# A change to a kernel

A Trainium2 kernel in Tile. Each change is traced through the code before it is run; then its result is given, and at the end why.

## The inputs

From the reference program:

~~~python
kernel_name = 'mk_adj_preln_d2_adj_512_771476'
def setup_inputs(seed: int = 0):
    np.random.seed(seed)
    _w = jnp.asarray
    def _rec_inputs():
        import jax
        import jax.numpy as jnp
        _gk = jax.random.key(seed)
        x = -0.0003929 + 0.9999 * jax.random.normal(jax.random.fold_in(_gk, 1), (64, 256, 512), jnp.float32)
        _a = jax.random.bernoulli(jax.random.fold_in(_gk, 2), 0.015625, (64, 256, 256))
        _a = jnp.logical_or(_a, jnp.eye(256, dtype=bool))
        _af = _a.astype(jnp.float32)
        _af = _af * jax.random.uniform(jax.random.fold_in(_gk, 3), (64, 256, 256), jnp.float32, 0.05, 1)
        adj = _af
        return x, adj
    x, adj = _rec_inputs()
    def _L0_gnn_setup():
        import jax, jax.numpy as jnp
        import numpy as np
        EPS = 1e-06
        key = jax.random.key(seed)
        k1, k2, k3 = jax.random.split(key, 3)
        B, N, F, O = (8, 4096, 512, 512)
        x = jax.random.normal(k1, (B, N, F), dtype=jnp.float32)
        adj = jax.random.uniform(k2, (B, N, N), dtype=jnp.float32)
        W = jax.random.normal(k3, (O, 2 * F), dtype=jnp.float32) * (1.0 / np.sqrt(2 * F))
        return {'x': x, 'adj': adj, 'W': W}
    _L0_gnn_all = _L0_gnn_setup()
    _L0_gnn_in = {k: v for k, v in _L0_gnn_all.items() if k in ('W', )}
    del _L0_gnn_all
    def _L1_gnn_setup():
        import jax, jax.numpy as jnp
        import numpy as np
        B, N, DIN, DOUT, K = (4, 2048, 512, 512, 3)
        key = jax.random.key(seed)
        ks = jax.random.split(key, 8)
        X = jax.random.normal(ks[0], (B, N, DIN), dtype=jnp.float32)
        A = jax.random.uniform(ks[1], (B, N, N), dtype=jnp.float32)
        Wv = jax.random.normal(ks[2], (DIN, DOUT), dtype=jnp.float32) * 0.02
        bv = jax.random.normal(ks[3], (DOUT,), dtype=jnp.float32) * 0.02
        aw = jax.random.normal(ks[4], (2 * DOUT, 1), dtype=jnp.float32) * 0.05
        ab = jax.random.normal(ks[5], (1,), dtype=jnp.float32) * 0.05
        Wk = jax.random.normal(ks[6], (K, DIN, DOUT), dtype=jnp.float32) * 0.02
        bk = jax.random.normal(ks[7], (K, DOUT), dtype=jnp.float32) * 0.02
        return {'X': X, 'A': A, 'Wv': Wv, 'bv': bv, 'aw': aw, 'ab': ab, 'Wk': Wk, 'bk': bk}
    _L1_gnn_all = _L1_gnn_setup()
    _L1_gnn_in = {k: v for k, v in _L1_gnn_all.items() if k in ('Wv', 'bv', 'aw', 'ab', 'Wk', 'bk', )}
    del _L1_gnn_all
    return {
        "x": x,
        "adj": adj,
        "L0_gnn_W": _L0_gnn_in["W"],
        "L1_gnn_Wv": _L1_gnn_in["Wv"],
        "L1_gnn_bv": _L1_gnn_in["bv"],
        "L1_gnn_aw": _L1_gnn_in["aw"],
        "L1_gnn_ab": _L1_gnn_in["ab"],
        "L1_gnn_Wk": _L1_gnn_in["Wk"],
        "L1_gnn_bk": _L1_gnn_in["bk"],
    }
~~~

## The kernel

This version passes the check below.

~~~python
from contextlib import ExitStack
import concourse.bass as bass
import concourse.tile as tile
from concourse import mybir
from concourse.masks import make_identity
from concourse._compat import with_exitstack
FP = mybir.dt.float32
BF = mybir.dt.bfloat16
AF = mybir.ActivationFunctionType
ALU = mybir.AluOpType
AX = mybir.AxisListType
P = 128
Q = 32
LN_EPS = 1e-5
DEG_EPS = 1e-6
SUM_EPS = 1e-12
SLOPE = 0.2
def bcast(ap, offset, n):
    return bass.AP(tensor=ap.tensor, offset=ap.offset + offset, ap=[[0, P], [1, n]])
@with_exitstack
def gnn_two_layers(ctx: ExitStack, tc: tile.TileContext, x, adj, w0, wv, bv, aw, ab, wk, bk, out):
    nc = tc.nc
    G, N, F = x.shape
    NC, FC, NW = N // P, F // P, wk.shape[0]
    assert N == NC * P and F == FC * P == 512 and NC == 2 and NW == 3
    half = F // 2
    HW = half + 2
    const = ctx.enter_context(tc.tile_pool(name="const", bufs=1))
    loads = ctx.enter_context(tc.tile_pool(name="loads", bufs=3))
    early = ctx.enter_context(tc.tile_pool(name="early", bufs=2))
    small = ctx.enter_context(tc.tile_pool(name="small", bufs=4))
    dram = ctx.enter_context(tc.tile_pool(name="dram", bufs=2, space=bass.MemoryType.DRAM))
    X, A = {}, {}
    def load(g, what):
        if what is X:
            X[g] = loads.tile([P, NC, F], FP, name="x")
            nc.sync.dma_start(X[g], x[g].rearrange("(c p) f -> p c f", p=P))
        else:
            A[g] = loads.tile([P, NC, N], FP, name="a", bufs=4)
            nc.sync.dma_start(A[g], adj[g].rearrange("(c p) j -> p c j", p=P))
    names = ("b11", "b21", "b22", "t1", "t2", "t3", "t4")
    def forms(name, width):
        return {k: const.tile([P, FC // 2, width], FP, name=f"{name}_{k}") for k in names}
    B0, B1, B2 = forms("l0", F), forms("l1", F), forms("l1s", HW)
    bk_sb = const.tile([P, F], FP, name="bk_sb")
    c0 = const.tile([P, 1], FP, name="c0")
    ident = const.tile([P, P], FP, name="ident")
    mhalf = const.tile([P, NC], FP, name="mhalf")
    zero = const.tile([P, F], BF, name="zero")
    def combine(b, b12):
        nc.vector.tensor_sub(b["t1"], b12, b["b11"])
        yield
        nc.vector.tensor_sub(b["t2"], b["b22"], b["t1"])
        yield
        nc.vector.tensor_sub(b["t3"], b["b22"], b12)
        yield
        nc.vector.tensor_sub(b["t4"], b["b21"], b["t2"])
        yield
    def weights_l0(w0_sb, sp, spp):
        b12 = sp.tile([P, FC // 2, F], FP, name="l0_b12")
        for oc in range(FC):
            for side in range(2):
                pt = spp.tile([P, FC, P], FP, name="tr")
                for k in range(FC):
                    kc = side * FC + k
                    nc.tensor.transpose(pt[:, k, :], w0_sb[oc][:, kc * P : (kc + 1) * P], ident)
                put = nc.scalar.copy if side else nc.vector.tensor_copy
                for kh, to in enumerate((b12, B0["b22"]) if side else (B0["b11"], B0["b21"])):
                    put(to[:, :, oc * P : (oc + 1) * P], pt[:, 2 * kh : 2 * kh + 2, :])
        for _ in combine(B0, b12):
            pass
    def flipped_on_pe(src, width, pool, spp, name):
        t = pool.tile([P, width // P, P, NC], FP, name=name, bufs=1)
        for c in range(NC):
            pt = spp.tile([P, FC, P], FP, name="tr")
            for k in range(width // P):
                nc.tensor.transpose(pt[:, k, :], src[:, c, k * P : (k + 1) * P], ident)
            (nc.scalar.copy if c else nc.vector.tensor_copy)(t[:, :, :, c], pt[:, : width // P, :])
        return t
    def weights_l1():
        aw_sb, *wv_sb, b12 = (work.tile([P, 2, F], FP, name=n, bufs=3 if n == "x1" else 1) for n in ("x1", "u", "o", "q1"))
        b12s = work.tile([P, NC, 2, HW], FP, name="e", bufs=2).rearrange("p c s w -> p (c s) w")[:, : FC // 2, :]
        scr, bv_sb = (work.tile([P, F], FP, name=n) for n in ("z0", "z1"))
        biases = [work.tile([P, F], FP, name=n) for n in ("m16_1", "m167_1", "tt")]
        vc = small.tile([P, 2, FC], FP, name="vc", bufs=1)
        cc = small.tile([P, 2], FP, name="cc", bufs=1)
        ab_sb = small.tile([P, 1], FP, name="ab_sb", bufs=1)
        src = [wk[k].rearrange("(h c p) o -> h p c o", p=P, h=2) for k in range(NW)]
        nc.sync.dma_start(aw_sb.rearrange("p s f -> p (s f)"), bcast(aw, 0, 2 * F))
        for h in range(2):
            nc.sync.dma_start(wv_sb[h], wv.rearrange("(h c p) o -> h p c o", p=P, h=2)[h])
        yield
        halves = ((b12s, 0, 1), (B2["b22"], 1, 1), (B2["b11"], 0, 0), (B2["b21"], 1, 0))
        for to, kh, col in halves:
            nc.sync.dma_start(to[:, :, :half], src[0][kh][:, :, col * half : (col + 1) * half])
            nc.gpsimd.memset(to[:, :, half + 1], 0.0)
        yield
        for to, k, kh in ((b12, 2, 0), (B1["b22"], 2, 1), (B1["b11"], 1, 0), (B1["b21"], 1, 1)):
            nc.sync.dma_start(to, src[k][kh])
        yield
        for c in range(FC):
            for s in range(2):
                nc.vector.scalar_tensor_tensor(scr, wv_sb[c // 2][:, c % 2, :], 1.0, aw_sb[:, s, :], op0=ALU.mult,
                                               op1=ALU.mult, accum_out=vc[:, s, c : c + 1])
            yield
        for to, kh, col in halves:
            nc.vector.tensor_copy(to[:, :, half], vc[:, col, 2 * kh : 2 * kh + 2])
        yield
        yield from combine(B2, b12s)
        nc.sync.dma_start(bv_sb, bcast(bv, 0, F))
        nc.sync.dma_start(ab_sb, bcast(ab, 0, 1))
        for k in range(NW):
            nc.sync.dma_start(biases[k], bcast(bk, k * F, F))
        yield
        for s in range(2):
            nc.vector.scalar_tensor_tensor(scr, bv_sb, 1.0, aw_sb[:, s, :], op0=ALU.mult, op1=ALU.mult,
                                           accum_out=cc[:, s : s + 1])
        nc.vector.scalar_tensor_tensor(c0, cc[:, 0:1], cc[:, 1:2], ab_sb, op0=ALU.add, op1=ALU.add)
        yield
        yield from combine(B1, b12)
        nc.vector.tensor_add(bk_sb, biases[0], biases[1])
        nc.vector.tensor_add(bk_sb, bk_sb, biases[2])
        yield
    def norm_relu(src, to):
        stats = small.tile([P, NC, 6], FP, name="stats")
        mv = small.tile([P, NC, 2], FP, name="mv")
        for c in range(NC):
            nc.vector.bn_stats(stats[:, c, :], src[:, c, :])
            nc.vector.bn_aggr(mv[:, c, :], stats[:, c, :])
            if c == 0:
                yield
        ve = small.tile([P, NC], FP, name="ve")
        nc.gpsimd.tensor_scalar(ve, mv[:, :, 1], LN_EPS, None, op0=ALU.add)
        rstd = small.tile([P, NC], FP, name="rstd")
        nc.gpsimd.tensor_tensor(rstd, ve, mhalf, op=ALU.pow)
        yield
        nmr = small.tile([P, NC], FP, name="nmr")
        nc.vector.scalar_tensor_tensor(nmr, mv[:, :, 0], -1.0, rstd, op0=ALU.mult, op1=ALU.mult)
        for c in range(NC):
            nc.scalar.activation(to[:, c, :], src[:, c, :], AF.Relu, bias=nmr[:, c : c + 1],
                                 scale=rstd[:, c : c + 1])
            yield
    class Flip:
        def __init__(self, width, name):
            self.width, self.name = width, name
            self.turned = early.tile([P, width // Q, Q, NC], FP, name=f"turned{width}", bufs=2 if width == N else 1)
            self.d = dram.tile([width, P // Q, Q * NC], FP, name="d" + name)
        def turn(self, src, c=slice(None)):
            nc.vector.transpose(self.turned.rearrange("p b r c -> p c b r")[:, c],
                                src.rearrange("p c (b s) -> p c b s", s=Q)[:, c])
        def put(self):
            for q in range(P // Q):
                nc.sync.dma_start(self.d[:, q, :].rearrange("(b s) m -> s b m", s=Q),
                                  self.turned[q * Q : (q + 1) * Q].rearrange("p b r c -> p b (r c)"))
        def get(self, pool, bufs=1):
            t = pool.tile([P, self.width // P, P, NC], FP, name=self.name, bufs=bufs)
            nc.sync.dma_start(t.rearrange("p k n c -> p k (n c)"),
                              self.d.rearrange("(k p) q m -> p k (q m)", p=P))
            return t
    def blocks(ht, pool, name, bufs=1):
        a11, a12, a21, a22 = (ht[:, 2 * k : 2 * k + 2, :, c] for c in range(2) for k in range(2))
        s1, s2, s3, s4 = (pool.tile([P, 2, P], FP, name=f"{name}_s{i}", bufs=bufs) for i in range(1, 5))
        nc.gpsimd.tensor_add(s1, a21, a22)
        nc.gpsimd.tensor_sub(s2, s1, a11)
        nc.gpsimd.tensor_sub(s3, a11, a21)
        nc.gpsimd.tensor_sub(s4, a12, s2)
        return a11, a12, a22, s1, s2, s3, s4
    def matmul(ps, lhs, rhs, start, stop):
        nc.tensor.matmul(ps, lhs, rhs, start=start, stop=stop, skip_group_check=True)
    def seven(a, b, banks, width, name, c12, c22, c11=None, c21=None):
        a11, a12, a22, s1, s2, s3, s4 = a
        p, r, d = (bank[:, :width] for bank in banks)
        def add(ps, lhs, rhs, start=False):
            for k in range(FC // 2):
                matmul(ps, lhs[:, k, :], rhs[:, k, :], start and k == 0, k == FC // 2 - 1)
        add(p, a11, b["b11"], True)
        nc.scalar.copy(r, p)
        yield
        add(p, s2, b["t2"])
        nc.scalar.copy(d, p)
        m16 = work.tile([P, width], FP, name=f"m16_{name}")
        nc.scalar.copy(m16, p)
        yield
        add(r, a12, b["b21"])
        if c11 is not None:
            nc.scalar.copy(c11, r)
        yield
        add(d, s3, b["t3"])
        m167 = work.tile([P, width], FP, name=f"m167_{name}")
        nc.scalar.copy(m167, d)
        yield
        add(p, s1, b["t1"], True)
        nc.vector.tensor_add(c22, p, m167)
        yield
        add(d, a22, b["t4"])
        if c21 is not None:
            nc.scalar.copy(c21, d)
        yield
        add(p, s4, b["b22"])
        nc.vector.tensor_add(c12, p, m16)
        yield
    def spread(accs, lt, rhs):
        for k in reversed(range(NC)):
            for c in range(NC):
                matmul(accs[c], lt[:, k, :, c], rhs[:, k, :], False, k == 0)
            yield
    H0T, ANT, X1, H1T, E, TT, Q1, SJI = ({} for _ in range(8))
    def scaled(a):
        deg = small.tile([P, NC], FP, name="deg")
        nc.vector.tensor_reduce(deg, a, AX.X, ALU.add)
        rdeg = small.tile([P, NC], FP, name="rdeg")
        nc.vector.tensor_scalar_max(deg, deg, DEG_EPS)
        nc.vector.reciprocal(rdeg, deg)
        an = early.tile([P, NC, N], FP, name="an", bufs=2)
        for c in range(NC):
            nc.scalar.mul(an[:, c, :], a[:, c, :], rdeg[:, c : c + 1])
        return an
    def prepare(g):
        h = early.tile([P, NC, F], FP, name="h", bufs=1)
        yield from norm_relu(X[g], h)
        flip = Flip(F, "h0t")
        flip.turn(h, 0)
        yield
        flip.turn(h, 1)
        flip.put()
        yield
        an = scaled(A[g])
        yield
        flip_a = Flip(N, "ant")
        flip_a.turn(an)
        flip_a.put()
        yield
        ht = flip.get(early)
        yield
        H0T[g] = blocks(ht, early, "h0t")
        yield
        ANT[g] = flip_a.get(early)
        yield
    def layer0(g):
        q = work.tile([P, NC, F], FP, name="q0")
        yield from seven(H0T.pop(g), B0, banks0, F, "0", q[:, 0, :], q[:, 1, :])
        steps = spread(banks0[1:], ANT.pop(g), q)
        next(steps)
        yield
        next(steps)
        x, x1 = X.pop(g), work.tile([P, NC, F], FP, name="x1", bufs=3)
        for c in range(NC):
            nc.vector.scalar_tensor_tensor(x1[:, c, :], banks0[1 + c], 0.0, x[:, c, :], op0=ALU.max, op1=ALU.add)
        X1[g] = x1
        yield
    def turn1(g):
        h = early.tile([P, NC, F], FP, name="h", bufs=1)
        yield from norm_relu(X1[g], h)
        flip = Flip(F, "h1t")
        flip.turn(h, 0)
        yield
        flip.turn(h, 1)
        flip.put()
        yield
        ht = flip.get(work, 2)
        yield
        H1T[g] = blocks(ht, work, "h1t", 2)
        yield
    def own(g):
        e = E[g] = work.tile([P, NC, 2, HW], FP, name="e", bufs=2)
        yield from seven(H1T[g], B2, [banks0[0]] + banks2, HW, "s", e[:, 0, 1, :], e[:, 1, 1, :],
                         e[:, 0, 0, :], e[:, 1, 0, :])
        sj = small.tile([P, NC], FP, name="sj")
        nc.vector.tensor_copy(sj, e[:, :, 0, half])
        si = small.tile([P, 2, NC], FP, name="si")
        nc.vector.tensor_scalar(si[:, 0, :], e[:, :, 1, half], c0, None, op0=ALU.add)
        nc.vector.tensor_scalar(si[:, 1, :], si[:, 0, :], SLOPE, None, op0=ALU.mult)
        SJI[g] = sj, si
        yield
    def transition(g):
        sj, si = SJI.pop(g)
        d = dram.tile([P, NC], FP, name="ds")
        nc.sync.dma_start(d, sj)
        yield
        row = work.tile([P, P, NC], FP, name="row")
        nc.sync.dma_start(row.rearrange("p n c -> p (n c)"),
                          d.rearrange("p c -> (p c)").rearrange("(o n) -> o n", o=1).to_broadcast([P, N]))
        yield
        z = [work.tile([P, NC, N], FP, name=f"z{i}") for i in range(2)]
        for i, scale in enumerate((1.0, SLOPE)):
            for c in range(NC):
                nc.scalar.activation(z[i][:, c, :].rearrange("p (c n) -> p c n", c=NC),
                                     row.rearrange("p n c -> p c n"), AF.Exp, bias=si[:, i, c : c + 1], scale=scale)
            yield
        nc.vector.tensor_max(z[0], z[0], z[1])
        yield
        tot = small.tile([P, NC], FP, name="tot")
        for c in range(NC):
            nc.vector.scalar_tensor_tensor(z[1][:, c, :], z[0][:, c, :], 1.0, A[g][:, c, :], op0=ALU.mult,
                                           op1=ALU.mult, accum_out=tot[:, c : c + 1])
        del A[g]
        yield
        rtot = small.tile([P, NC], FP, name="rtot")
        nc.vector.tensor_scalar(tot, tot, SUM_EPS, None, op0=ALU.add)
        nc.vector.reciprocal(rtot, tot)
        t = early.tile([P, NC, N], FP, name="an", bufs=2)
        for c in range(NC):
            nc.scalar.mul(t[:, c, :], z[1][:, c, :], rtot[:, c : c + 1])
        yield
        flip = Flip(N, "tt")
        flip.turn(t)
        flip.put()
        yield
        TT[g] = flip.get(work)
        yield
    def pair(g):
        q = Q1[g] = work.tile([P, NC, F], FP, name="q1")
        yield from seven(H1T.pop(g), B1, banks1, F, "1", q[:, 0, :], q[:, 1, :])
    def twice(g):
        e, tt, x1, q = E.pop(g), TT.pop(g), X1.pop(g), Q1.pop(g)
        def seed(c):
            nc.vector.tensor_add(banks1[c].rearrange("p (s f) -> p s f", s=2), e[:, c, :, :half],
                                 bk_sb.rearrange("p (s f) -> p s f", s=2))
        u = work.tile([P, NC, F], FP, name="u")
        steps = spread(banks1[1:], tt, q)
        seed(0)
        next(steps)
        yield
        next(steps)
        for c in range(NC):
            nc.scalar.copy(u[:, c, :], banks1[1 + c])
        yield
        seed(1)
        yield
        o = work.tile([P, NC, F], FP, name="o")
        for c in range(NC):
            for k in range(NC):
                matmul(banks1[c], tt[:, k, :, c], u[:, k, :], False, k == NC - 1)
            nc.vector.scalar_tensor_tensor(o[:, c, :], banks1[c], 0.0, x1[:, c, :], op0=ALU.max, op1=ALU.add)
            yield
        nc.sync.dma_start(out[g].rearrange("(c p) f -> p c f", p=P), o)
        yield
    def loads_of(g):
        for what in (X, A):
            load(g, what)
            yield
    def first(sp, spp):
        load(0, X)
        w0_sb = [sp.tile([P, 2 * F], FP, name=f"w0_sb{oc}") for oc in range(FC)]
        for oc in range(FC):
            nc.sync.dma_start(w0_sb[oc], w0[oc * P : (oc + 1) * P, :])
        load(0, A)
        for what in (X, A):
            load(1, what)
        make_identity(nc, ident)
        nc.gpsimd.memset(mhalf, -0.5)
        nc.gpsimd.memset(zero, 0.0)
        h = early.tile([P, NC, F], FP, name="h", bufs=1)
        for _ in norm_relu(X[0], h):
            pass
        H0T[0] = blocks(flipped_on_pe(h, F, early, spp, "h0t"), early, "h0t")
        weights_l0(w0_sb, sp, spp)
        ANT[0] = flipped_on_pe(scaled(A[0]), N, early, spp, "ant")
    TURN = ("EWU NL NEU mUIWL NL NNU NEL EWNU EUL ENL ENL EWP WNL L IO MP MO MP WO MP EMO NMP WO WP O WO MOP")
    LAST = "mEU UE UO UO U UO P O EEP O EEP O EEP OOO eP E eP P u ue ueu eu uep ep ep ep ep p p V V V V V V"
    def run(order, pieces):
        for step in order.replace(" ", ""):
            next(pieces.get(step, iter(())), None)
    with tc.manual_schedule(engines={getattr(mybir.EngineType, e) for e in ("PE", "DVE", "Activation", "Pool", "SP")}):
        with tc.tile_pool(name="setup", bufs=1) as sp, \
                tc.tile_pool(name="setup_ps", bufs=3, space=bass.MemoryType.PSUM) as spp:
            first(sp, spp)
        work = ctx.enter_context(tc.tile_pool(name="work", bufs=1))
        psum = ctx.enter_context(tc.tile_pool(name="psum", bufs=1, space=bass.MemoryType.PSUM))
        banks0 = [psum.tile([P, F], FP, name=f"bank0_{i}") for i in range(3)]
        banks1 = [psum.tile([P, F], FP, name=f"bank1_{i}") for i in range(3)]
        banks2 = [psum.tile([P, F], FP, name=f"bank2_{i}") for i in range(2)]
        for bank in banks0[1:] + banks1[1:] + banks2:
            nc.tensor.matmul(bank, zero[:, :P], zero, start=True, stop=True)
        norms, w = {}, weights_l1()
        for g in range(G):
            norms[g] = turn1(g)
            run(TURN, {"I": loads_of(g + 2) if g + 2 < G else iter(()), "N": prepare(g + 1) if g + 1 < G else iter(()),
                       "L": layer0(g), "M": norms[g], "W": w,
                       **({"m": norms.pop(g - 1), "O": own(g - 1)} if g > 0 else {}),
                       **({"E": transition(g - 2), "P": pair(g - 2)} if g > 1 else {}),
                       **({"U": twice(g - 3)} if g > 2 else {})})
        run(LAST, {"m": norms.pop(G - 1), "U": twice(G - 3), "E": transition(G - 2), "P": pair(G - 2),
                   "O": own(G - 1), "u": twice(G - 2), "e": transition(G - 1), "p": pair(G - 1), "V": twice(G - 1)})
_INS = ["x", "adj", "L0_gnn_W", "L1_gnn_Wv", "L1_gnn_bv", "L1_gnn_aw", "L1_gnn_ab", "L1_gnn_Wk", "L1_gnn_bk"]
_OUTS = [((64, 256, 512), "float32")]
def kernel(**inputs):
    import numpy as _np
    import concourse.bacc as _bacc
    import concourse.tile as _tile
    from concourse import mybir as _mybir
    from concourse.bass_utils import run_bass_kernel_spmd as _run
    nc = _bacc.Bacc("TRN2", target_bir_lowering=False, num_devices=1)
    arrays, args = {}, []
    for name in _INS:
        a = _np.ascontiguousarray(inputs[name])
        arrays[f"in_{name}_dram"] = a
        args.append(nc.dram_tensor(f"in_{name}_dram", a.shape, _mybir.dt.from_np(a.dtype), kind="ExternalInput").ap())
    for i, (shape, dtype) in enumerate(_OUTS):
        dt = _mybir.dt.from_np(_np.dtype(dtype))
        args.append(nc.dram_tensor(f"out_{i}_dram", shape, dt, kind="ExternalOutput").ap())
    with _tile.TileContext(nc) as tc:
        gnn_two_layers(tc, *args)
    r = _run(nc, [arrays], core_ids=[0])
    got = tuple(r.results[0][f"out_{i}_dram"] for i in range(len(_OUTS)))
    return got[0]
~~~

## The check

Each version is built for the chip and then run in the instruction-level simulator with its race detector on. The run must end, and the outputs must be finite and agree with the reference within bounds. A version can fail by a data race, a semaphore race, a deadlock, NaN or inf, wrong values, a read of memory that it has not written, or a refusal by the build. The simulator fills memory that was never written with NaN and refuses most reads of bytes that still belong to an earlier tile. Tile gives a tile its slot at its first write; tiles of one tag take their slots in the order in which the code first writes them, while other ready work may be reordered; a deadlock over slots is found when the kernel is built.

## Change 1, to the kernel above

~~~diff
--- before.py
+++ after.py
@@ -1,3 +1,4 @@
+import itertools
 from contextlib import ExitStack
 import concourse.bass as bass
 import concourse.tile as tile
@@ -29,6 +30,11 @@
     loads = ctx.enter_context(tc.tile_pool(name="loads", bufs=3))
     early = ctx.enter_context(tc.tile_pool(name="early", bufs=2))
     small = ctx.enter_context(tc.tile_pool(name="small", bufs=4))
+    work = ctx.enter_context(tc.tile_pool(name="work", bufs=1))
+    psum = ctx.enter_context(tc.tile_pool(name="psum", bufs=1, space=bass.MemoryType.PSUM))
+    banks0 = [psum.tile([P, F], FP, name=f"bank0_{i}") for i in range(3)]
+    banks1 = [psum.tile([P, F], FP, name=f"bank1_{i}") for i in range(3)]
+    banks2 = [psum.tile([P, F], FP, name=f"bank2_{i}") for i in range(2)]
     dram = ctx.enter_context(tc.tile_pool(name="dram", bufs=2, space=bass.MemoryType.DRAM))
     X, A = {}, {}
     def load(g, what):
@@ -47,49 +53,47 @@
     ident = const.tile([P, P], FP, name="ident")
     mhalf = const.tile([P, NC], FP, name="mhalf")
     zero = const.tile([P, F], BF, name="zero")
-    def combine(b, b12):
-        nc.vector.tensor_sub(b["t1"], b12, b["b11"])
-        yield
-        nc.vector.tensor_sub(b["t2"], b["b22"], b["t1"])
-        yield
-        nc.vector.tensor_sub(b["t3"], b["b22"], b12)
-        yield
-        nc.vector.tensor_sub(b["t4"], b["b21"], b["t2"])
-        yield
-    def weights_l0(w0_sb, sp, spp):
-        b12 = sp.tile([P, FC // 2, F], FP, name="l0_b12")
-        for oc in range(FC):
-            for side in range(2):
-                pt = spp.tile([P, FC, P], FP, name="tr")
-                for k in range(FC):
-                    kc = side * FC + k
-                    nc.tensor.transpose(pt[:, k, :], w0_sb[oc][:, kc * P : (kc + 1) * P], ident)
-                put = nc.scalar.copy if side else nc.vector.tensor_copy
-                for kh, to in enumerate((b12, B0["b22"]) if side else (B0["b11"], B0["b21"])):
-                    put(to[:, :, oc * P : (oc + 1) * P], pt[:, 2 * kh : 2 * kh + 2, :])
-        for _ in combine(B0, b12):
-            pass
-    def flipped_on_pe(src, width, pool, spp, name):
-        t = pool.tile([P, width // P, P, NC], FP, name=name, bufs=1)
-        for c in range(NC):
-            pt = spp.tile([P, FC, P], FP, name="tr")
-            for k in range(width // P):
-                nc.tensor.transpose(pt[:, k, :], src[:, c, k * P : (k + 1) * P], ident)
-            (nc.scalar.copy if c else nc.vector.tensor_copy)(t[:, :, :, c], pt[:, : width // P, :])
+    def combine(b, b12, eng=(nc.vector,) * 4):
+        for e, to, x, y in zip(eng, ("t3", "t1", "t2", "t4"), ("b22", None, "b22", "b21"), (None, "b11", "t1", "t2")):
+            e.tensor_sub(b[to], b12 if x is None else b[x], b12 if y is None else b[y])
+            yield
+    def turned_on_pe(blocks, banks):
+        for i in range(0, len(blocks), FC):
+            pt = next(banks).rearrange("p (k n) -> p k n", k=FC)
+            for k, block in enumerate(blocks[i : i + FC]):
+                nc.tensor.transpose(pt[:, k, :], block, ident)
+            yield pt
+    def weights_l0(w0_sb, b12, banks):
+        for side, to in enumerate(((B0["b11"], B0["b21"]), (b12, B0["b22"]))):
+            pts = turned_on_pe([w0_sb[oc][:, (side * FC + k) * P :][:, :P] for oc in range(FC) for k in range(FC)], banks)
+            for oc, pt in enumerate(pts):
+                for kh in range(2):
+                    (nc.scalar.copy if oc % 2 else nc.vector.tensor_copy)(to[kh][:, :, oc * P : (oc + 1) * P],
+                                                                         pt[:, 2 * kh : 2 * kh + 2, :])
+    def flipped_on_pe(src, width, banks, pool, name, bufs=1):
+        t = pool.tile([P, width // P, P, NC], FP, name=name, bufs=bufs)
+        for c in range(NC):
+            for pt in turned_on_pe([src[:, c, k * P : (k + 1) * P] for k in range(width // P)], banks):
+                (nc.scalar.copy if c else nc.vector.tensor_copy)(t[:, :, :, c], pt[:, : width // P, :])
         return t
+    def spare(name, bufs=1):
+        return work.tile([P, 2, F], FP, name=name, bufs=bufs).rearrange("p s f -> p (s f)")
     def weights_l1():
-        aw_sb, *wv_sb, b12 = (work.tile([P, 2, F], FP, name=n, bufs=3 if n == "x1" else 1) for n in ("x1", "u", "o", "q1"))
-        b12s = work.tile([P, NC, 2, HW], FP, name="e", bufs=2).rearrange("p c s w -> p (c s) w")[:, : FC // 2, :]
+        aw_sb = spare("x1", 4).rearrange("p (s f) -> p s f", s=2)
+        wv_sb = [work.tile([P, NC, 2, HW], FP, name="e", bufs=2).rearrange("p c s w -> p (c s w)")[:, : 2 * F]
+                 .rearrange("p (c f) -> p c f", c=2) for _ in range(2)]
+        b12s = spare("u")[:, : FC // 2 * HW].rearrange("p (c w) -> p c w", w=HW)
+        b12 = spare("o").rearrange("p (c f) -> p c f", f=F)
         scr, bv_sb = (work.tile([P, F], FP, name=n) for n in ("z0", "z1"))
-        biases = [work.tile([P, F], FP, name=n) for n in ("m16_1", "m167_1", "tt")]
+        two = work.tile([P, FC, P, NC], FP, name="h1t", bufs=2).rearrange("p k n c -> p (k n c)")
+        biases = [two[:, :F], two[:, F:], work.tile([P, F], FP, name="tt")]
         vc = small.tile([P, 2, FC], FP, name="vc", bufs=1)
         cc = small.tile([P, 2], FP, name="cc", bufs=1)
         ab_sb = small.tile([P, 1], FP, name="ab_sb", bufs=1)
         src = [wk[k].rearrange("(h c p) o -> h p c o", p=P, h=2) for k in range(NW)]
-        nc.sync.dma_start(aw_sb.rearrange("p s f -> p (s f)"), bcast(aw, 0, 2 * F))
+        nc.sync.dma_start(aw_sb, bcast(aw, 0, 2 * F))
         for h in range(2):
             nc.sync.dma_start(wv_sb[h], wv.rearrange("(h c p) o -> h p c o", p=P, h=2)[h])
-        yield
         halves = ((b12s, 0, 1), (B2["b22"], 1, 1), (B2["b11"], 0, 0), (B2["b21"], 1, 0))
         for to, kh, col in halves:
             nc.sync.dma_start(to[:, :, :half], src[0][kh][:, :, col * half : (col + 1) * half])
@@ -97,6 +101,10 @@
         yield
         for to, k, kh in ((b12, 2, 0), (B1["b22"], 2, 1), (B1["b11"], 1, 0), (B1["b21"], 1, 1)):
             nc.sync.dma_start(to, src[k][kh])
+        nc.sync.dma_start(bv_sb, bcast(bv, 0, F))
+        nc.sync.dma_start(ab_sb, bcast(ab, 0, 1))
+        for k in range(NW):
+            nc.sync.dma_start(biases[k], bcast(bk, k * F, F))
         yield
         for c in range(FC):
             for s in range(2):
@@ -105,23 +113,22 @@
             yield
         for to, kh, col in halves:
             nc.vector.tensor_copy(to[:, :, half], vc[:, col, 2 * kh : 2 * kh + 2])
-        yield
         yield from combine(B2, b12s)
-        nc.sync.dma_start(bv_sb, bcast(bv, 0, F))
-        nc.sync.dma_start(ab_sb, bcast(ab, 0, 1))
-        for k in range(NW):
-            nc.sync.dma_start(biases[k], bcast(bk, k * F, F))
-        yield
         for s in range(2):
             nc.vector.scalar_tensor_tensor(scr, bv_sb, 1.0, aw_sb[:, s, :], op0=ALU.mult, op1=ALU.mult,
                                            accum_out=cc[:, s : s + 1])
         nc.vector.scalar_tensor_tensor(c0, cc[:, 0:1], cc[:, 1:2], ab_sb, op0=ALU.add, op1=ALU.add)
-        yield
-        yield from combine(B1, b12)
         nc.vector.tensor_add(bk_sb, biases[0], biases[1])
         nc.vector.tensor_add(bk_sb, bk_sb, biases[2])
         yield
-    def norm_relu(src, to):
+        yield from combine(B1, b12, (nc.gpsimd,) * 4)
+    def finished(steps):
+        while True:
+            try:
+                next(steps)
+            except StopIteration as end:
+                return end.value
+    def norm_relu(src):
         stats = small.tile([P, NC, 6], FP, name="stats")
         mv = small.tile([P, NC, 2], FP, name="mv")
         for c in range(NC):
@@ -136,10 +143,12 @@
         yield
         nmr = small.tile([P, NC], FP, name="nmr")
         nc.vector.scalar_tensor_tensor(nmr, mv[:, :, 0], -1.0, rstd, op0=ALU.mult, op1=ALU.mult)
-        for c in range(NC):
-            nc.scalar.activation(to[:, c, :], src[:, c, :], AF.Relu, bias=nmr[:, c : c + 1],
+        h = early.tile([P, NC, F], FP, name="h", bufs=1)
+        for c in range(NC):
+            nc.scalar.activation(h[:, c, :], src[:, c, :], AF.Relu, bias=nmr[:, c : c + 1],
                                  scale=rstd[:, c : c + 1])
             yield
+        return h
     class Flip:
         def __init__(self, width, name):
             self.width, self.name = width, name
@@ -216,8 +225,7 @@
             nc.scalar.mul(an[:, c, :], a[:, c, :], rdeg[:, c : c + 1])
         return an
     def prepare(g):
-        h = early.tile([P, NC, F], FP, name="h", bufs=1)
-        yield from norm_relu(X[g], h)
+        h = yield from norm_relu(X[g])
         flip = Flip(F, "h0t")
         flip.turn(h, 0)
         yield
@@ -236,21 +244,21 @@
         yield
         ANT[g] = flip_a.get(early)
         yield
-    def layer0(g):
-        q = work.tile([P, NC, F], FP, name="q0")
-        yield from seven(H0T.pop(g), B0, banks0, F, "0", q[:, 0, :], q[:, 1, :])
-        steps = spread(banks0[1:], ANT.pop(g), q)
+    def layer0(g, banks=None, name="0"):
+        banks = banks or banks0
+        q = work.tile([P, NC, F], FP, name=f"q{name}")
+        yield from seven(H0T.pop(g), B0, banks, F, name, q[:, 0, :], q[:, 1, :])
+        steps = spread(banks[1:], ANT.pop(g), q)
         next(steps)
         yield
         next(steps)
-        x, x1 = X.pop(g), work.tile([P, NC, F], FP, name="x1", bufs=3)
-        for c in range(NC):
-            nc.vector.scalar_tensor_tensor(x1[:, c, :], banks0[1 + c], 0.0, x[:, c, :], op0=ALU.max, op1=ALU.add)
+        x, x1 = X.pop(g), work.tile([P, NC, F], FP, name="x1", bufs=4)
+        for c in range(NC):
+            nc.vector.scalar_tensor_tensor(x1[:, c, :], banks[1 + c], 0.0, x[:, c, :], op0=ALU.max, op1=ALU.add)
         X1[g] = x1
         yield
     def turn1(g):
-        h = early.tile([P, NC, F], FP, name="h", bufs=1)
-        yield from norm_relu(X1[g], h)
+        h = yield from norm_relu(X1[g])
         flip = Flip(F, "h1t")
         flip.turn(h, 0)
         yield
@@ -261,9 +269,9 @@
         yield
         H1T[g] = blocks(ht, work, "h1t", 2)
         yield
-    def own(g):
+    def own(g, p=None):
         e = E[g] = work.tile([P, NC, 2, HW], FP, name="e", bufs=2)
-        yield from seven(H1T[g], B2, [banks0[0]] + banks2, HW, "s", e[:, 0, 1, :], e[:, 1, 1, :],
+        yield from seven(H1T[g], B2, [p or banks0[0]] + banks2, HW, "s", e[:, 0, 1, :], e[:, 1, 1, :],
                          e[:, 0, 0, :], e[:, 1, 0, :])
         sj = small.tile([P, NC], FP, name="sj")
         nc.vector.tensor_copy(sj, e[:, :, 0, half])
@@ -339,48 +347,65 @@
         for what in (X, A):
             load(g, what)
             yield
-    def first(sp, spp):
+    def set_bits(banks):
+        for bank in banks:
+            nc.tensor.matmul(bank, zero[:, :P], zero, start=True, stop=True)
+    def first(tr_banks):
         load(0, X)
-        w0_sb = [sp.tile([P, 2 * F], FP, name=f"w0_sb{oc}") for oc in range(FC)]
+        w0_sb = [spare(*n) for n in (("x1", 4), ("q1",), ("u",), ("o",))]
         for oc in range(FC):
             nc.sync.dma_start(w0_sb[oc], w0[oc * P : (oc + 1) * P, :])
-        load(0, A)
-        for what in (X, A):
-            load(1, what)
+        for g, what in ((1, X), (0, A), (1, A)):
+            load(g, what)
         make_identity(nc, ident)
         nc.gpsimd.memset(mhalf, -0.5)
         nc.gpsimd.memset(zero, 0.0)
-        h = early.tile([P, NC, F], FP, name="h", bufs=1)
-        for _ in norm_relu(X[0], h):
-            pass
-        H0T[0] = blocks(flipped_on_pe(h, F, early, spp, "h0t"), early, "h0t")
-        weights_l0(w0_sb, sp, spp)
-        ANT[0] = flipped_on_pe(scaled(A[0]), N, early, spp, "ant")
-    TURN = ("EWU NL NEU mUIWL NL NNU NEL EWNU EUL ENL ENL EWP WNL L IO MP MO MP WO MP EMO NMP WO WP O WO MOP")
+        set_bits(banks0[1:] + banks1[1:])
+        h = finished(norm_relu(X[0]))
+        H0T[0] = blocks(flipped_on_pe(h, F, tr_banks, early, "h0t"), early, "h0t")
+        b12 = spare("q0").rearrange("p (c f) -> p c f", f=F)
+        weights_l0(w0_sb, b12, tr_banks)
+        sums = combine(B0, b12, (nc.gpsimd,) + (nc.vector,) * 3)
+        for _ in range(3):
+            next(sums)
+        yield
+        next(sums)
+        yield
+        ANT[0] = flipped_on_pe(scaled(A[0]), N, tr_banks, early, "ant")
+        yield
+    def second(tr_banks):
+        h = yield from norm_relu(X[1])
+        t = flipped_on_pe(h, F, tr_banks, work, "h1t", 2)
+        yield
+        H0T[1] = blocks(t, work, "h1t", 2)
+        yield
+        ANT[1] = flipped_on_pe(scaled(A[1]), N, tr_banks, early, "ant")
+        set_bits(banks2)
+        yield
+    TURN = "EU NL NEU mUIL NL NNU NEL ENU EUL ENL ENL EP NL L IO MP MO MP O MP EMO NMP O P O O MOP"
+    FIRST = (
+        "F IIWWA SSA FA SSA FSSA QB QA B QA QQB A QQA WB aWB aQSB QaWQB aaWWB WWB "
+        "aQIC bWWC bIRWC bWaC RbaWC bWC bRC "
+        "IbOC ROPC ROP cROP cbROP RcOP RcOOE cP RcRP "
+        "EDo cDo NEEDo EENDo cEDo NEDo NDoo eNEDk INeDk EdeNU deNU eUkU kUdk dkNeUkp NeNp edkIp Nep dIp dp p "
+    )
     LAST = "mEU UE UO UO U UO P O EEP O EEP O EEP OOO eP E eP P u ue ueu eu uep ep ep ep ep p p V V V V V V"
     def run(order, pieces):
         for step in order.replace(" ", ""):
             next(pieces.get(step, iter(())), None)
     with tc.manual_schedule(engines={getattr(mybir.EngineType, e) for e in ("PE", "DVE", "Activation", "Pool", "SP")}):
-        with tc.tile_pool(name="setup", bufs=1) as sp, \
-                tc.tile_pool(name="setup_ps", bufs=3, space=bass.MemoryType.PSUM) as spp:
-            first(sp, spp)
-        work = ctx.enter_context(tc.tile_pool(name="work", bufs=1))
-        psum = ctx.enter_context(tc.tile_pool(name="psum", bufs=1, space=bass.MemoryType.PSUM))
-        banks0 = [psum.tile([P, F], FP, name=f"bank0_{i}") for i in range(3)]
-        banks1 = [psum.tile([P, F], FP, name=f"bank1_{i}") for i in range(3)]
-        banks2 = [psum.tile([P, F], FP, name=f"bank2_{i}") for i in range(2)]
-        for bank in banks0[1:] + banks1[1:] + banks2:
-            nc.tensor.matmul(bank, zero[:, :P], zero, start=True, stop=True)
-        norms, w = {}, weights_l1()
-        for g in range(G):
-            norms[g] = turn1(g)
+        norms = {g: turn1(g) for g in range(G)}
+        tr_banks = itertools.cycle([banks1[0], *banks2])
+        run(FIRST, {"F": first(tr_banks), "S": second(itertools.cycle(banks2)), "W": weights_l1(),
+                    "I": itertools.chain(*map(loads_of, range(2, 6))), "A": layer0(0), "B": layer0(1, banks1, "1"),
+                    "C": layer0(2), "D": layer0(3), "Q": prepare(2), "R": prepare(3), "N": prepare(4),
+                    "a": norms[0], "b": norms[1], "c": norms[2], "d": norms[3], "O": own(0), "o": own(1, banks1[0]),
+                    "k": own(2), "P": pair(0), "p": pair(1), "E": transition(0), "e": transition(1), "U": twice(0)})
+        for g in range(4, G):
             run(TURN, {"I": loads_of(g + 2) if g + 2 < G else iter(()), "N": prepare(g + 1) if g + 1 < G else iter(()),
-                       "L": layer0(g), "M": norms[g], "W": w,
-                       **({"m": norms.pop(g - 1), "O": own(g - 1)} if g > 0 else {}),
-                       **({"E": transition(g - 2), "P": pair(g - 2)} if g > 1 else {}),
-                       **({"U": twice(g - 3)} if g > 2 else {})})
-        run(LAST, {"m": norms.pop(G - 1), "U": twice(G - 3), "E": transition(G - 2), "P": pair(G - 2),
+                       "L": layer0(g), "M": norms[g], "m": norms[g - 1], "O": own(g - 1), "E": transition(g - 2),
+                       "P": pair(g - 2), "U": twice(g - 3)})
+        run(LAST, {"m": norms[G - 1], "U": twice(G - 3), "E": transition(G - 2), "P": pair(G - 2),
                    "O": own(G - 1), "u": twice(G - 2), "e": transition(G - 1), "p": pair(G - 1), "V": twice(G - 1)})
 _INS = ["x", "adj", "L0_gnn_W", "L1_gnn_Wv", "L1_gnn_bv", "L1_gnn_aw", "L1_gnn_ab", "L1_gnn_Wk", "L1_gnn_bk"]
 _OUTS = [((64, 256, 512), "float32")]
~~~

### Trace

**Step 1, the diff in order.**
- `work`, `psum` and the eight PSUM tiles are created at the top; the `setup` and `setup_ps` pools vanish.
- `combine` takes an engine tuple and the order t3, t1, t2, t4.
- `turned_on_pe`, `weights_l0` and `flipped_on_pe` transpose into `banks1[0]` and `banks2`.
- `weights_l1` borrows tags x1, e, u, o, z0, z1, h1t and tt, with fewer yields.
- `norm_relu` creates `h` itself at its third step.
- `layer0` takes banks and a name, and x1 gets 4 slots. `own` takes `p`.
- `set_bits`, `first` and `second` are new or rewritten. `FIRST` runs graphs 0 to 3 and the loop starts at g = 4.

**Step 2, space.** PSUM holds 3 + 3 + 2 = 8 one-bank tiles, which fills the 8 banks. SBUF per partition comes to const about 75.5 KB, loads 20.5, early 26.6, small 1.6 and work about 74.9 (x1 now 16384 bytes). That is about 199,000 bytes, against about 208 KiB (about 212,800). It fits by more than 5 KiB.

**Step 3, `combine`.** The zip gives t3 = b22 - b12, t1 = b12 - b11, t2 = b22 - t1 and t4 = b21 - t2, the same formulas, with each operand ready when read. GpSimd touches only SBUF here. F1 does three of them and F2 does t4. `layer0(0)` first reads t2 at A2 and t4 at A6, and F2 stands between A2 and A3. Closed.

**Step 4, borrowed shapes.** `e` has 2·2·258 = 1032 elements and is cut to 1024. `b12s` needs 516 of the 1024 in `u`. `two` has 4·128·2 = 1024, two rows of 512. For `b12s`, column `half + 1` gets the memset, column `half` gets the copy at W7, and the rest comes by DMA, all before `combine(B2, b12s)`. No unwritten read appears.

**Step 5, order of pieces in `FIRST`.** `seven` has 7 steps, `layer0` 9, `prepare` 11, `turn1` 8, `own` 8, `transition` 9, `twice` 6, `second` 7 and `weights_l1` 15.
- S6 (H0T[1]) precedes B1, and S7 (ANT[1]) precedes B8. Q10 precedes C1, and R10 precedes D1.
- a8 precedes O1, b8 precedes o1, c8 precedes k1. W15 precedes P1.
- O8 precedes E1, o8 precedes e1, and E9 and P7 precede U1.
- d stops at 7, and its eighth step is `m` of the g = 4 turn. No dictionary lookup is early.

**Step 6, slots.**
- x1: w0, aw, then graphs 0 to 3. C9 reuses w0's slot; D9 reuses aw's, last read at W11.
- e: graph 2's first write is at k3 (`nc.scalar.copy(c11, r)`), and graph 0's last read is U3 (`seed(1)`), directly before in `eUkU`.
- h: S3–S5, Q3–Q6, a3–a6, b3–b6, R3–R6, c3–c6, N3–N6 and d3–d6 never overlap.
- ant: A9 before S7, B9 before Q11, C9 before R11, D9 before N11.
- A4 is loaded after E6 and A5 after e6.

These follow program order.

**Step 7, h1t.** Its first writes are `two`, S5, a7, b7, c7, d7, with 2 slots. a7 follows W11, b7 follows B6, c7 follows P6. d7 takes graph 1's slot, yet `dp p` puts d7 before p6, whose `add(d, a22, b["t4"])` still reads that tile. Is this a cycle? The DMA of d7 sits on SP; p6 is on PE and needs nothing from SP issued after d7. SP waits while PE, ACT and DVE go on, so the printed dependencies form no cycle. It remains only a mild risk.

**Step 8, sharing of banks in time.** C finishes with `banks0[0]` at C7, before O1; O7 precedes D1; D7 precedes k1. P7 precedes o1 on `banks1[0]`, and o7 precedes U1. U5 precedes p1. Tile tracks accesses to each tile, so data order is kept.

**Step 9, written bits.** Matmuls into r and d carry no start, so `set_bits(banks0[1:] + banks1[1:])` serves them. Banks2 is used for transposes and then gets `set_bits(banks2)` in S7, before O1. For these banks the question closes.

`banks1[0]` never gets `set_bits`. Who sets its bits for `twice`? `seed(0)` is a VectorE write, and then `matmul(banks1[c], tt[:, k, :, c], u[:, k, :], False, ...)` must add onto it. In the old order `pair`, with `add(p, a11, b["b11"], True)` and p 512 columns wide, was the last matmul user of that bank, so all 512 columns had bits set.

**Step 10, the same bank after `own(1, banks1[0])`.** Near the end the order is P7, then o1 to o8, then U1 to U6, then p1. In `own`, `p` is `bank[:, :width]` with width HW = 258, and seven's first and fifth steps call `add(p, ..., True)`. The Trainium skill's PSUM page states that a first matmul clears the bits of the whole 2 KiB bank on the quadrants it writes, whichever bytes are written. It adds that bits are then set only on output columns, and that VectorE writes neither set nor clear them.

After o5 the bits of columns 0–257 are set and those of columns 258–511 are clear. o7 writes only 0–257.

U1 runs `seed(0)`, filling 512 columns with e + bk_sb. U1 and U2 run `spread` on `banks1[1:]` only. At U4, with c = 0 and k = 0, columns 0–257 add onto the seed, while columns 258–511 overwrite it and set their bits; k = 1 then adds. No full-width matmul touches `banks1[0]` between o7 and U4, since p1 comes after U6.

**Step 11, effect.** For graph 0, nodes 0–127, output columns 258–511 lose the own term and the summed bias. The values stay finite. Graph 1 is spared, because pair(1) runs full width before `twice(1)`. In the loop `own` uses `banks0[0]`, which `layer0` reopens with start. The lost term is roughly tenths beside outputs near one, on 128·254 outputs, well above rounding.

**Step 12, weighing.** The seed loss happens on every schedule, since PE order is fixed. The h1t inversion of step 7 forms no cycle by the printed lines. Doubt remains over how wide the bounds are and how exactly bits are cleared. The forecast is finite wrong values in graph 0.

Verdict before the run: it gives wrong values (chance of passing: 27 in 100).

### Result

The version passed the check.

## Why change 1 passed

A near version deadlocked:

~~~text
DeadlockException: Deadlock detected!
Tile x1_818 (needed by I-819, InstTensorScalarPtr from kernel.py::257) is waiting for a slot of tag 'x1' (without tag= or offset=, a tile's tag is its name) of pool 'work' (bufs=3); all of that tag's slots are held by x1_378, x1_464, x1_580.
If the tiles on a line above must be live at the same time, raise bufs= for their tag or give some of them another tag.
  line 427, in kernel: with _tile.TileContext(nc) as tc:
~~~

From that version to this one:

~~~diff
--- before.py
+++ after.py
@@ -80,5 +80,5 @@
         return work.tile([P, 2, F], FP, name=name, bufs=bufs).rearrange("p s f -> p (s f)")
     def weights_l1():
-        aw_sb = spare("x1", 3).rearrange("p (s f) -> p s f", s=2)
+        aw_sb = spare("x1", 4).rearrange("p (s f) -> p s f", s=2)
         wv_sb = [work.tile([P, NC, 2, HW], FP, name="e", bufs=2).rearrange("p c s w -> p (c s w)")[:, : 2 * F]
                  .rearrange("p (c f) -> p c f", c=2) for _ in range(2)]
@@ -253,5 +253,5 @@
         yield
         next(steps)
-        x, x1 = X.pop(g), work.tile([P, NC, F], FP, name="x1", bufs=3)
+        x, x1 = X.pop(g), work.tile([P, NC, F], FP, name="x1", bufs=4)
         for c in range(NC):
             nc.vector.scalar_tensor_tensor(x1[:, c, :], banks[1 + c], 0.0, x[:, c, :], op0=ALU.max, op1=ALU.add)
@@ -353,5 +353,5 @@
     def first(tr_banks):
         load(0, X)
-        w0_sb = [spare(*n) for n in (("x1", 3), ("q1",), ("u",), ("o",))]
+        w0_sb = [spare(*n) for n in (("x1", 4), ("q1",), ("u",), ("o",))]
         for oc in range(FC):
             nc.sync.dma_start(w0_sb[oc], w0[oc * P : (oc + 1) * P, :])
@@ -388,5 +388,5 @@
         "aQIC bWWC bIRWC bWaC RbaWC bWC bRC "
         "IbOC ROPC ROP cROP cbROP RcOP RcOOE cP RcRP "
-        "EDo cDo NEEDo EENDo cEDo NEDo NDoo eNEDk INeDk EdeNUk deNUk eUkU kdU dkNeUkp NeNp edkIp Nep dIp dp p "
+        "EDo cDo NEEDo EENDo cEDo NEDo NDoo eNEDk INeDk EdeNU deNU eUkU kUdk dkNeUkp NeNp edkIp Nep dIp dp p "
     )
     LAST = "mEU UE UO UO U UO P O EEP O EEP O EEP OOO eP E eP P u ue ueu eu uep ep ep ep ep p p V V V V V V"
~~~

The nearest break is the ring of `x1` slots. In printed order its tiles are the first `w0_sb`, `aw_sb`, then graphs 0 to 3. D9 writes graph 3's tile in `INeDk`; graph 0's tile is last read on the same engine, DVE, in U5 (`kUdk`), which comes later. DVE would wait for its own later instruction. The near version had `bufs=3`: its message names `x1_818`, needed by an `InstTensorScalarPtr`, with three holders. These are likely graph 3's tile and graphs 0 to 2. With `work.tile([P, NC, F], FP, name="x1", bufs=4)` graph 3 takes `aw_sb`'s slot, last read at W11. The deciding rule, a slot returns only after its last reader, comes from the code's order and the message.

The schedule line closes a second risk on tag `e`. In the near order k3 stood in `EdeNUk`, so ScalarE's `nc.scalar.copy(c11, r)` for graph 2 needed graph 0's slot, read until U3's `seed(1)`, which waits for U2's copies queued behind k3 on ScalarE. The new `eUkU` puts k3 after U3. The message does not name this pair; that it would deadlock alone is not run.

The trace in hindsight. Steps 10 to 12 produced the wrong forecast. By the PSUM page the trace's reading stands: `own(1, banks1[0])` opens with `start` on 258 columns, clearing the whole bank's bits, and U4 would overwrite the seed in columns 258–511. The pass disagrees with that page or hides the loss; no run shows which. The simulator may clear only the written columns, or the bounds may tolerate it: 128·254 = 32,512 of 8,388,608 outputs, 0.39%. Step 11 assumed "well above rounding" means beyond the bounds, though the check prints no metric; that small share was computable beforehand. On trn2 the page still predicts the loss, not run. In the earlier kernel `own` used `banks0[0]`, never seeded, so it was protected.

Step 6 reached the slots but, for x1, named only reuse of w0's and aw's; it did not say that with three slots D9 would need graph 0's slot, which U5 frees only later. Its `eUkU` reading and step 7's counts are right.

To carry over. When a software-pipelined prologue reorders pieces over a fixed ring of tiles, check for each new tile that the last reader of the slot it takes precedes it on every in-order engine involved. Keep a predicted loss on the chip separate from whether unprinted bounds would show it.
